# A change to a kernel

A Trainium2 kernel in raw Bass. Each change is traced through the code before it is run; then its result is given, and at the end why.

## The inputs

From the reference program:

~~~python
kernel_name = 'mk_adaln_attn_ffn_d1_seqx_r8_23c13e'
~~~

The reference program's inputs, by name, type and shape:

~~~text
x: float32 [32, 32, 256]
cond_2048: float32 [32, 256]
L0_cond_ada_w: float32 [256, 1536]
L0_cond_ada_b: float32 [1536]
L0_cond_qkv_w: float32 [256, 6144]
L0_cond_qkv_b: float32 [6144]
L0_cond_out_w: float32 [2048, 256]
L0_cond_out_b: float32 [256]
L0_cond_ffn_w1: float32 [256, 1024]
L0_cond_ffn_b1: float32 [1024]
L0_cond_ffn_w2: float32 [1024, 256]
L0_cond_ffn_b2: float32 [256]
L0_attn_Wz: float32 [256, 256]
L0_attn_bz: float32 [256]
L0_attn_Wn: float32 [256, 256]
L0_attn_bn: float32 [256]
L0_cond2_coupling: float32 [256, 256]
L0_cond2_bias: float32 [256]
L0_ffn_Wr: float32 [16, 256]
L0_ffn_br: float32 [16]
L0_ffn_W1: float32 [1024, 256]
L0_ffn_W2: float32 [256, 1024]
~~~

## The kernel

This version passes the check below. Parts that the changes do not touch are left out, as marked.

~~~python
from contextlib import ExitStack
import concourse.bass as bass
from concourse import mybir
ALU = mybir.AluOpType
ACT = mybir.ActivationFunctionType
F32 = mybir.dt.float32
F16 = mybir.dt.float16
BF16 = mybir.dt.bfloat16
AX_X = mybir.AxisListType.X
P = 128
B, T, D = 32, 32, 256
N = B * T
KB = D // P
H, DH = 16, 128
QUAD = 4
NQUAD = H // QUAD
HALF = N // 2
NH = N // HALF
G = N // P
NB4 = P // T
MLP = 4 * D
MB = MLP // P
NBLK, TOPK = 16, 4
# ... lines 24 to 26 left out
UNROLL = 4
STAGE_H = (0.5 * DT, 0.5 * DT, DT, DT / 6.0)
BIG = 3.0e38
# ... lines 30 to 48 left out
NBANK = 5
USE_PROJ = [0, 10, 16, 22]
USE_V = [4, 5, 6, 7, 8, 9, 14, 15]
USE_PV = [20, 26, 30, 35]
USE_OUT = [[28, 29, 32, 37], [33, 34, 38, 39]]
USES_PER_PASS = 40
# ... lines 55 to 60 stand in the diff
            return ctx.enter_context(nc.sbuf_tensor(name, shape, dt))
        def sem(name):
            return ctx.enter_context(nc.semaphore(name))
        bank = [ctx.enter_context(nc.psum_tensor(f"bank{i}", [P, 512], F32)) for i in range(NBANK)]
        score = ctx.enter_context(nc.psum_tensor("score", [P, 2, 512], F32))
        spare = ctx.enter_context(nc.psum_tensor("spare", [P, 512], F32))
        x_sb = sb("x_sb", [P, KB, N])
        cond_sb = sb("cond_sb", [P, KB, B])
        adaw_sb = sb("adaw_sb", [P, KB, 6 * D])
        vec = sb("vec", [P, NVEC])
        br_sb = sb("br_sb", [P, NBLK])
# ... lines 72 to 81 left out
        wr_sb = sb("wr_sb", [P, KB, NBLK])
# ... lines 83 to 85 left out
        ident = sb("ident", [P, P], BF16)
        ada = sb("ada", [P, 6, KB, B])
# ... lines 88 to 93 left out
        eps_log = sb("eps_log", [P, 1])
        x1 = sb("x1", [P, KB, N])
        big = sb("big", [P, 2 * 4096])
# ... lines 97 to 103 stand in the diff
        pairs_sb = adaw_sb[:].rearrange("p k n -> p (k n)").bitcast(F16)
        wqk_pair = pairs_sb[:, 0:2048].rearrange("p (r c n) -> p r c n", r=2, c=2)
        wv_pair = pairs_sb[:, 2048:4096].rearrange("p (c k n) -> p c k n", c=2, k=KB)
        wo_pair = pairs_sb[:, 4096:6144].rearrange("p (c j n) -> p c j n", c=2, j=QUAD)
        pass_b = sb("pass_b", [P, 3, QUAD])
        smax = sb("smax", [P, G])
        ssum = sb("ssum", [P, G])
        srec = sb("srec", [P, G])
        sc = sb("sc", [P, G, T])
        pe_ = sb("pe_", [P, G, T])
# ... lines 114 to 127 left out
        za = sb("za", [P, HALF])
        zb = square[:, 1]
        f1_pair = wqk_sb[:].rearrange("p j k w d -> p (j k w d)").bitcast(F16).rearrange("p (c n) -> p c n", c=2)
# ... lines 131 to 137 stand in the diff
        square_of = ((square[:, 0], square[:, 1]), (npos[:], za[:]))
        drive = sb("drive", [P, KB, N])
        drive_pair = sb("drive_pair", [P, 2, T, KB * B], F16)
        c2_shifted = sb("c2_shifted", [P, KB])
        scaled_eye = sb("scaled_eye", [P, P], F16)
        qs = sb("qs", [P, 3, KB, B])
        ps = sb("ps", [P, KB * B])
        pscaled = sb("pscaled", [P, 5, KB * B])
        q_group = sb("q_group", [P, KB, UNROLL, B])
        q_flat = q_group[:].rearrange("p k t b -> p k (t b)")
        th16 = sb("th16", [P, KB * B], F16)
        th32 = sb("th32", [P, KB * B])
        thlo = sb("thlo", [P, KB * B], F16)
        sq = sb("sq", [P, KB * B])
        cub = sb("cub", [P, KB * B])
        base = sb("base", [P, KB * B])
        lin = sb("lin", [P, 3, KB * B])
        pacc = sb("pacc", [P, KB * B])
# ... lines 156 to 166 stand in the diff
            return vec[:, a:b] if j is None else vec[:, a + j:a + j + 1]
        x_loaded = [sem(f"x_loaded{h}") for h in range(NH)]
        small_loaded = sem("small_loaded")
# ... lines 170 to 185 left out
        full = [sem(f"full{i}") for i in range(NBANK)]
# ... lines 187 to 218 left out
        clip_ready = sem("clip_ready")
        p_scaled = sem("p_scaled")
        q_high_ready = sem("q_high_ready")
# ... lines 222 to 253 stand in the diff
            return start * (USES_PER_PASS // NBANK) + use // NBANK + 1
        NPAR = USES_PER_PASS // NBANK
        NSPLIT = len(SPLIT_ORDER)
        def split_arrays(kind, part):
            if kind == "qk":
                return wqk_sb[:, part].rearrange("p k w d -> p (k w d)"), wqk_pair[:, part % 2]
            if kind == "v":
                return wv_sb[:, part], wv_pair[:, :, part]
            o = slice(part * QUAD // 2, (part + 1) * QUAD // 2)
            return wo_sb[:, o].rearrange("p j n -> p (j n)"), wo_pair[:, :, o].rearrange("p c j n -> p c (j n)")
        def mlp_arrays(t):
# ... lines 265 to 268 left out
            hi, lo = ((f1_pair[:, 0], f1_pair[:, 1]), f2_parts, (w2_pair[:, 0], w2_pair[:, 1]),
                      (w1_pair[:, 0], w1_pair[:, 1]))[f]
            return w, hi[:, s], lo[:, s]
        class Own:
            def __init__(self, eng, semaphore):
                self.eng, self.sem, self.n, self.base = eng, semaphore, 0, 0
            def step(self, ins):
                ins.then_inc(self.sem, 1)
# ... lines 277 to 297 stand in the diff
        def _(sp):
            for h in range(NH):
                s = slice(h * HALF, (h + 1) * HALF)
                sp.dma_start(x_sb[:, :, s], xT[:, :, s]).then_inc(x_loaded[h], 16)
            for j in range(QUAD):
                sp.dma_start(wqk_sb[:, j], wqk[j]).then_inc(qk_loaded[j], 16)
            sp.dma_start(wv_sb[:], wv[0]).then_inc(v_loaded, 16)
            sp.dma_start(wo_sb[:], wo[:, 0:QUAD]).then_inc(o_loaded, 16)
            for dst, src in ((br_sb, br), (f1_sb, ffn_w1), (f2_sb, ffn_w2), (wz_sb, wzT), (wn_sb, wnT),
                             (coup_sb, coupT), (wr_sb, wrT), (w1_sb, w1T), (w2_sb, w2T)):
                sp.dma_start(dst[:], src).then_inc(late_loaded, 16)
            with sp.Fori(0, NQUAD - 1) as i:
                for t, (kind, part) in enumerate(SPLIT_ORDER):
                    if (kind, part) in (("v", 0), ("o", 0)):
                        continue
                    sp.wait_ge(split_ready, i * NSPLIT + t + 1)
                    if kind == "qk":
                        sp.dma_start(wqk_sb[:, part],
                                     wqk[bass.ds(i * QUAD + QUAD + part, 1)].rearrange("a p k w d -> (a p) k w d")
                                     ).then_inc(qk_loaded[part], 16)
                    elif kind == "v":
                        sp.dma_start(wv_sb[:], wv[bass.ds(i + 1, 1)].rearrange("a p k n -> (a p) k n")
# ... lines 320 to 333 stand in the diff
            nc.gpsimd.memset(ones[:], 1.0 / D).then_inc(ones_ready, 1)
            own.step(nc.gpsimd.memset(ident[:], 0.0))
            own.wait()
            nc.gpsimd.affine_select(out=ident[:], in_=ident[:], compare_op=ALU.not_equal, fill=1.0, base=0,
                                    pattern=[[-1, P]], channel_multiplier=1).then_inc(ident_ready, 1)
            own.step(nc.gpsimd.memset(ptx[:], 0.0))
            own.step(nc.gpsimd.memset(wscale[:], WSCALE))
            own.step(nc.gpsimd.memset(scaled_eye[:], 0.0))
            own.wait()
# ... lines 343 to 345 left out
            with pool.Fori(0, NQUAD) as i:
                def scale(t):
                    kind, part = SPLIT_ORDER[t]
                    loaded = {"qk": qk_loaded[part % QUAD], "v": v_loaded, "o": o_loaded}[kind]
                    w, _ = split_arrays(kind, part)
                    pool.wait_ge(loaded, i * 16 + 16)
                    nc.gpsimd.tensor_tensor(w, w, wscale[:], ALU.mult).then_inc(scaled_ready, 1)
                def split(t):
                    w, pair = split_arrays(*SPLIT_ORDER[t])
                    pool.wait_ge(w_high_ready, i * NSPLIT + t + 1)
                    nc.gpsimd.tensor_tensor(pair[:, 1], w, pair[:, 0], ALU.subtract).then_inc(split_ready, 1)
# ... lines 357 to 376 left out
            for parts in (range(0, 8), range(8, 16)):
                for t in parts:
                    w, _, _ = mlp_arrays(t)
                    nc.gpsimd.tensor_tensor(w, w, wscale[:], ALU.mult).then_inc(mlp_scaled, 1)
                for t in parts:
                    w, high_part, low_part = mlp_arrays(t)
                    pool.wait_ge(mlp_high_ready, t + 1)
                    nc.gpsimd.tensor_tensor(low_part, w, high_part, ALU.subtract).then_inc(mlp_split, 1)
            pool.wait_ge(mlp_split, 16)
        @block.scalar
        def _(act):
# ... lines 388 to 421 left out
            with act.Fori(0, NQUAD) as i:
                def high(use, dst, bias=None):
                    act.wait_ge(full[bank_of(use)], i * NPAR + count_of(use))
                    src = bank[bank_of(use)][:]
                    if bias is None:
                        ins = nc.scalar.activation(dst, src, ACT.Copy)
                    else:
                        ins = nc.scalar.activation(dst, src, ACT.Identity, bias=bias)
# ... lines 430 to 498 left out
            def empty(use, dst, func, bias=0.0, scale=1.0):
                act.wait_ge(full[bank_of(use)], count_of(use))
                nc.scalar.activation(dst, bank[bank_of(use)][:], func, bias=bias, scale=scale
                                     ).then_inc(free[bank_of(use)], 1)
            def mlp_high(t):
                w, high_part, _ = mlp_arrays(t)
                act.wait_ge(mlp_scaled, t + 1)
                nc.scalar.activation(high_part, w, ACT.Copy).then_inc(mlp_high_ready, 1)
# ... lines 507 to 511 left out
            for h in range(NH):
                logs(NH + h)
                own.wait()
# ... lines 515 to 518 left out
            for h in range(NH):
                for m in range(MB):
# ... lines 521 to 527 left out
                    act.wait_ge(free[bank_of(use)], count_of(use) + 1)
# ... lines 529 to 541 left out
            for h in range(NH):
                for ob in range(KB):
# ... lines 544 to 546 left out
                    empty(use, tz_of[n % 2], ACT.Tanh, bias=hb[:, ob:ob + 1], scale=0.5)
# ... lines 548 to 551 left out
                    nc.scalar.activation(tn[:], nneg, ACT.Tanh, scale=0.5).then_inc(tn_ready, 1)
                    n += 1
            drive_bias(n - 1)
            ROWS = recovery_rows()
# ... lines 556 to 561 stand in the diff
                    act.wait_ge(q_ready, i * (4 * UNROLL) + n + 1)
                    src = (qs[:, s - 1] if s else qn[:]).rearrange("p k b -> p (k b)")
                    nc.scalar.activation(th16[:], src, ACT.Tanh).then_inc(th16_ready, 1)
                    nc.scalar.activation(th32[:], src, ACT.Tanh).then_inc(th32_ready, 1)
                    if s == 0:
                        act.wait_ge(p_ready, i * UNROLL + u + 1)
                        for j in range(4):
                            scale_p(j)
                    if s == 1:
                        scale_p(4)
# ... lines 572 to 605 stand in the diff
                return nc.tensor.matmul(dst, lhsT, rhs, start=start, stop=stop, **kw)
            def parts3(dst, a, b):
                return sum3(dst, ((a, b),))
            def sum3(dst, operands, start=True, stop=True):
                for n, (a, b) in enumerate(operands):
                    mm(dst, a[:, 0], b[:, 0], start and n == 0, False)
                    mm(dst, a[:, 0], b[:, 1], False, False)
                    last = mm(dst, a[:, 1], b[:, 0], False, stop and n == len(operands) - 1)
                return last
            def mean_of(src, n):
                h = n % NH
                for k in range(KB):
                    last = mm(score[:, h], ones[:], src[:, k, h * HALF:(h + 1) * HALF], k == 0, k == KB - 1)
                last.then_inc(mean_ready, 1)
            def var_of(n):
                for k in range(KB):
                    pe.wait_ge(square_ready, n * KB + k + 1)
                    last = mm(var_bank(n), ones[:], square_of[n % NH][k], k == 0, k == KB - 1)
                last.then_inc(var_ready, 1)
# ... lines 625 to 631 left out
            for c in range(6 * KB):
                for k in range(KB):
                    last = mm(bank[0][:, c * B:(c + 1) * B], adaw_sb[:, k, c * P:(c + 1) * P], cond_sb[:, k],
                              k == 0, k == KB - 1)
            last.then_inc(ada_summed, 1)
            pe.wait_ge(x1_ready, NH)
            with pe.Fori(0, NQUAD) as i:
                def fill(use):
                    pe.wait_ge(free[bank_of(use)], i * NPAR + count_of(use))
                    return bank[bank_of(use)]
                def taken(use):
                    pe.wait_ge(free[bank_of(use)], i * NPAR + count_of(use) + 1)
                def project(j):
                    pe.wait_ge(split_ready, i * NSPLIT + SPLIT_ORDER.index(("qk", j)) + 1)
                    weights = wqk_pair[:, j % 2].rearrange("p c (k w d) -> p c k w d", k=KB, w=2)
                    for h in range(NH):
                        for w in range(2):
                            use = USE_PROJ[j] + h * 2 + w
                            dst = fill(use)
                            sum3(dst[:], [(weights[:, :, k, w], x1_pair[:, :, k, h * HALF:(h + 1) * HALF])
                                          for k in range(KB)]).then_inc(full[bank_of(use)], 1)
                def scores(j):
# ... lines 654 to 657 left out
                    for g in range(G):
                        q, k = (qk_sb[:, j % 2, w, :, g * P:(g + 1) * P] for w in range(2))
                        last = parts3(score[:, g // 4, (g % 4) * P:(g % 4 + 1) * P], q, k)
                    last.then_inc(scores_ready, 1)
                def values(*gs):
                    if gs[0] == 0:
                        pe.wait_ge(split_ready, i * NSPLIT + SPLIT_ORDER.index(("v", 1)) + 1)
# ... lines 665 to 669 left out
                def mix(j):
# ... lines 671 to 674 left out
                    for h in range(NH):
                        use = USE_PV[j] + h
                        dst = fill(use)
                        for g in range(4 * h, 4 * h + 4):
                            last = parts3(dst[:, (g % 4) * P:(g % 4 + 1) * P], v_sb[:, g, :, j * DH:(j + 1) * DH],
                                          ptx[:, :, g])
                        last.then_inc(full[bank_of(use)], 1)
                def out_project(pair, c, js):
                    use = USE_OUT[pair][c]
                    h, ob = c // KB, c % KB
                    first, end = js[0] == 2 * pair, js[-1] == 2 * pair + 1
# ... lines 686 to 692 left out
                    last = sum3(dst[:], [(wo_pair[:, :, j, ob * P:(ob + 1) * P], ao_pair[:, j, :, h * HALF:(h + 1) * HALF])
# ... lines 694 to 721 left out
            def fill(use):
                pe.wait_ge(free[bank_of(use)], count_of(use))
                return bank[bank_of(use)]
            def product(use, weights, rhs, nk):
                dst = fill(use)
                for k in range(nk):
                    last = mm(dst[:], weights(k), rhs(k), k == 0, k == nk - 1)
                last.then_inc(full[bank_of(use)], 1)
# ... lines 730 to 735 left out
            def hidden_layer(h):
# ... lines 737 to 740 left out
                for m in range(MB):
                    dst = fill(USE_F1[h] + m)
                    sum3(dst[:], [(weights[:, :, k, m * P:(m + 1) * P], x1_pair[:, :, k, h * HALF:(h + 1) * HALF])
                                  for k in range(KB)]).then_inc(full[bank_of(USE_F1[h] + m)], 1)
            def output_layer(h):
# ... lines 746 to 748 left out
                for m in range(MB):
                    pe.wait_ge(hid_low_ready, h * MB + m + 1)
                    for ob in range(KB):
                        s = slice(m * D + ob * P, m * D + (ob + 1) * P)
                        hi, lo = (hid_pair[:, m, c, h * HALF:(h + 1) * HALF] for c in range(2))
                        mm(dst[ob][:], f2_parts[0][:, s], hi, m == 0, False)
                        mm(dst[ob][:], f2_parts[0][:, s], lo, False, False)
                        last = mm(dst[ob][:], f2_parts[1][:, s], hi, False, m == MB - 1)
                        if m == MB - 1:
                            last.then_inc(full[bank_of(USE_F2[h] + ob)], 1)
# ... lines 759 to 769 left out
            gates(1)
            def hidden(part):
# ... lines 772 to 780 stand in the diff
            with pe.Fori(0, T // UNROLL) as i:
                for n in range(4 * UNROLL):
                    dst = score[:, n % 2]
                    for c in range(2):
                        mm(dst[:, 0:KB * B], scaled_eye[:],
                           drive_pair[:, c, bass.ds(i * UNROLL + n // 4, 1)].rearrange("p a n -> p (a n)"), c == 0, False,
                           skip_group_check=True)
                    pe.wait_ge(th16_ready, i * (4 * UNROLL) + n + 1)
                    for parts, src, ready in ((coup_parts, th16, None), (coup_parts[0:1], thlo, lo_ready)):
                        if ready is not None:
                            pe.wait_ge(ready, i * (4 * UNROLL) + n + 1)
                        for part in parts:
                            for ob in range(KB):
                                for k in range(KB):
# ... lines 795 to 851 stand in the diff
            V = nc.vector
# ... lines 853 to 859 stand in the diff
            def tok(ap):
                return ap.rearrange("p (b t) -> p b t", t=T)
            def centre(src, n):
                h = n % NH
                dve.wait_ge(mean_ready, n + 1)
                for k in range(KB):
                    V.tensor_tensor(centred_of[h][k], src[:, k, h * HALF:(h + 1) * HALF], score[:, h], ALU.subtract
                                    ).then_inc(centred_ready, 1)
            def normalised(n, dst):
# ... lines 869 to 872 left out
                own.wait()
                own.step(V.scalar_tensor_tensor(newton, newton, -0.5, var[:, h], ALU.mult, ALU.mult))
                own.wait()
                own.step(V.scalar_tensor_tensor(rstd[:, h], newton, 1.5, rstd[:, h], ALU.add, ALU.mult))
                own.wait()
                for k in range(KB):
                    own.step(V.tensor_tensor(dst[:, k, s], centred_of[h][k], rstd[:, h], ALU.mult))
            def modulate(n, shift, scale, dst, apart=False):
                h = n % NH
                s = slice(h * HALF, (h + 1) * HALF)
                own.wait()
                for k in range(KB):
                    own.step(V.tensor_tensor(tok(dst[:, k, s]), tok(dst[:, k, s]), mod(scale, k, h), ALU.mult))
                own.wait()
                for k in range(KB):
                    last = V.tensor_tensor(tok(dst[:, k, s]), tok(dst[:, k, s]), mod(shift, k, h), ALU.add)
                    if apart:
                        last.then_inc(normed, 1)
                    elif k < KB - 1:
                        own.step(last)
                if apart:
                    for k in range(KB):
                        dve.wait_ge(x1_high_ready, n * KB + k + 1)
                        last = V.tensor_tensor(x1_pair[:, 1, k, s], dst[:, k, s], x1_pair[:, 0, k, s], ALU.subtract)
                        if k < KB - 1:
                            own.step(last)
                last.then_inc(x1_ready, 1)
# ... lines 900 to 911 left out
            own.wait()
# ... lines 913 to 916 left out
            own.wait()
# ... lines 918 to 920 left out
            with dve.Fori(0, NQUAD) as i:
# ... lines 922 to 927 left out
                def low(use, hi, lo, bias=None):
                    pairs[0] += 1
                    dve.wait_ge(high_ready, i * PAIRS + pairs[0])
                    if bias is None:
                        ins = V.tensor_tensor(lo, bank[bank_of(use)][:], hi, ALU.subtract)
                    else:
                        ins = V.scalar_tensor_tensor(lo, bank[bank_of(use)][:], bias, hi, ALU.add, ALU.subtract)
                    ins.then_inc(free[bank_of(use)], 1)
                def low_proj(j, k):
                    h, w = k // 2, k % 2
                    hi, lo = (qk_sb[:, j % 2, w, c, h * HALF:(h + 1) * HALF] for c in range(2))
# ... lines 939 to 1022 left out
            def wait_full(use):
                dve.wait_ge(full[bank_of(use)], count_of(use))
# ... lines 1025 to 1067 left out
            def drive_lows(n):
                h, ob = n // KB, n % KB
                at = slice(ob * B + h * (B // NH), ob * B + (h + 1) * (B // NH))
# ... lines 1071 to 1076 left out
            V.tensor_scalar(ps[:], cond_sb[:].rearrange("p k b -> p (k b)"), PSHIFT, None, ALU.subtract).then_inc(p_ready, 1)
            own.step(V.tensor_scalar(c2_shifted[:], v_("c2_b"), PSHIFT, None, ALU.subtract))
            own.wait()
# ... lines 1080 to 1082 left out
            own.wait()
            own.step(V.tensor_copy(coup_parts[0][:], coup_rest[:]))
            own.wait()
            own.step(V.tensor_tensor(coup_parts[1][:], coup_rest[:], coup_parts[0][:], ALU.subtract))
            own.wait()
            V.tensor_scalar(hb[:], v_("bz"), 0.5, None, ALU.mult).then_inc(coup_ready, 1)
            bias2 = sq[:].rearrange("p (k b) -> p k b", k=KB)
            own.step(V.tensor_tensor(bias2, ada[:, GATE2], v_("ffn_b2").unsqueeze(2).broadcast_to([P, KB, B]), ALU.mult))
            own.wait()
# ... lines 1092 to 1094 left out
            own.wait()
            residual(0)
            hidden_lows(1)
            dve.wait_ge(hid_low_ready, NH * MB)
# ... lines 1099 to 1111 left out
            def low(t, s):
                dve.wait_ge(th32_ready, 4 * t + s + 1)
                V.tensor_tensor(thlo[:], th32[:], th16[:], ALU.subtract).then_inc(lo_ready, 1)
            def stage(t, s, own_q, q, linear, ready, second=None, third=None, late=False):
# ... lines 1116 to 1121 left out
                cubed = mark(stt(kb(cub[:]), kb(sq[:]), -3.0 - 3.0 * own_q / STAGE_H[s], q, ALU.add, ALU.mult))
                if not late:
                    low(t, s)
                ready()
                dve.wait_ge(dve_step, cubed)
# ... lines 1127 to 1138 stand in the diff
                    dve.wait_ge(logits_done, t // UNROLL + 1)
                    dve.wait_ge(q_low_ready, KB * (t // UNROLL + 1))
                V.tensor_scalar(q_group[:, :, (t - 1) % UNROLL], qn[:], CLAMP, -CLAMP, ALU.min, ALU.max
                                ).then_inc(q_clipped, 1)
            def split_q(n, k):
                dve.wait_ge(q_high_ready, n + 1)
                V.tensor_tensor(q_low[:, k], q_flat[:, k], q_high[:, k], ALU.subtract).then_inc(q_low_ready, 1)
            summed = None
            for t in range(T):
# ... lines 1148 to 1173 left out
                dve.wait_ge(q_clipped, t + 1)
# ... lines 1175 to 1185 left out
                add_p(q0, ROWS[4][1])
                dve.wait_ge(q_ready, 4 * t + 4)
                stage(t, 3, 1.0 / 3.0, q3, lin[:, 2], lambda: dve.wait_ge(dve_step, lined[2]),
# ... lines 1189 to 1243 stand in the diff
    from concourse.bass_utils import run_bass_kernel_spmd
    a = {k: np.asarray(v) for k, v in inputs.items()}
    def rows(w, *shape):
        return w.reshape(-1, P, *w.shape[1:]).swapaxes(0, 1).reshape(P, -1, *(shape or w.shape[1:]))
    def column(v):
        return v.reshape(-1, P).T
    qkv = a["L0_cond_qkv_w"].reshape(KB, P, 3, H, DH)
    arrays = {
        "xT": rows(a["x"].transpose(2, 0, 1).reshape(D, N)),
# ... lines 1253 to 1278 left out
~~~

## The check

Each version is built for the chip and then run in the instruction-level simulator with its race detector on. The run must end, and the outputs must be finite and agree with the reference within bounds. A version can fail by a data race, a semaphore race, a deadlock, NaN or inf, wrong values, a read of memory that it has not written, or a refusal by the build. The simulator fills memory that was never written with NaN and refuses most reads of bytes that still belong to an earlier tile.

## Change 1, to the kernel above

~~~diff
--- before.py
+++ after.py
@@ -55,6 +55,7 @@
 CSCALE = 64.0
 SPLIT_ORDER = [("qk", 0), ("v", 0), ("v", 1), ("qk", 1), ("qk", 2), ("o", 0), ("o", 1), ("qk", 3)]
 WSCALE = 16.0
+DROP = -2.0 ** 24
 def build(nc, xT, condT, ada_w, vecs, br, wqk, wv, wo, ffn_w1, ffn_w2, wzT, wnT, coupT, wrT, w1T, w2T, out):
     with ExitStack() as ctx:
         def sb(name, shape, dt=F32):
@@ -97,7 +98,6 @@
         qk_sb = big[:, 0:4096].bitcast(F16).rearrange("p (r w c n) -> p r w c n", r=2, w=2, c=2)
         v_sb = big[:, 4096:8192].bitcast(F16).rearrange("p (g c n) -> p g c n", g=G, c=2)
         hid = big[:, :].rearrange("p (m n) -> p m n", m=MB)
-        hid_of = big[:, :].rearrange("p (s m n) -> p s m n", s=G, m=MB)
         ao_sb = sb("ao_sb", [P, QUAD, N])
         ao_pair = ao_sb[:].rearrange("p j n -> p (j n)").bitcast(F16).rearrange("p (j c n) -> p j c n", j=QUAD, c=2)
         x1_pair = x1[:].rearrange("p k n -> p (k n)").bitcast(F16).rearrange("p (c k n) -> p c k n", c=2, k=KB)
@@ -131,7 +131,8 @@
         f2_parts = (wv_sb[:].rearrange("p k n -> p (k n)").bitcast(F16), wo_sb[:].rearrange("p j n -> p (j n)").bitcast(F16))
         w1_pair = f2_sb[:].rearrange("p m n -> p (m n)").bitcast(F16).rearrange("p (c n) -> p c n", c=2)
         w2_pair = f1_sb[:].rearrange("p k n -> p (k n)").bitcast(F16).rearrange("p (c n) -> p c n", c=2)
-        masked_pair = big[:, :].bitcast(F16).rearrange("p (s m c n) -> p s m c n", s=G, m=MB, c=2)
+        h_half = big[:, 0:MB * P].rearrange("p (a n) -> p a n", a=2)
+        h_pair = big[:, MB * P:2 * MB * P].bitcast(F16).rearrange("p (c m n) -> p c m n", c=2, m=MB)
         hid_pair = big[:, :].bitcast(F16).rearrange("p (m c n) -> p m c n", m=MB, c=2)
         gelu_of = (npos[:], za[:])
         centred_of = ((centred[:, 0], centred[:, 1]), (nn_[:], tn[:]))
@@ -156,11 +157,10 @@
         qn = sb("qn", [P, KB, B])
         q_high = sb("q_high", [P, KB, P], F16)
         q_low = sb("q_low", [P, KB, P], F16)
-        lg = sb("lg", [P, G, NBLK + TOPK])
-        top8 = sb("top8", [P, G, 8])
-        lgr = sb("lgr", [P, G, NBLK + TOPK])
-        mask = sb("mask", [P, G, NBLK], BF16)
-        maskx = ao_sb[:].rearrange("p j n -> p (j n)").bitcast(BF16).rearrange("p (g n) -> p g n", g=G)
+        lg = sb("lg", [P, NBLK + TOPK])
+        top8 = sb("top8", [P, 8])
+        lgr = sb("lgr", [P, NBLK + TOPK])
+        dropped = sb("dropped", [P, NBLK], BF16)
         osb = x1
         def v_(name, j=None):
             a, b = VEC[name]
@@ -222,32 +222,32 @@
         q_low_ready = sem("q_low_ready")
         q_clipped = sem("q_clipped")
         logits_done = sem("logits_done")
+        topk_step = sem("topk_step")
+        dropped_ready = sem("dropped_ready")
+        hidden_full = sem("hidden_full")
+        h_ready = sem("h_ready")
+        h_high_ready = sem("h_high_ready")
+        h_low_ready = sem("h_low_ready")
+        out_full = sem("out_full")
         th16_ready = sem("th16_ready")
         th32_ready = sem("th32_ready")
         lo_ready = sem("lo_ready")
         coupled = sem("coupled")
         p_ready = sem("p_ready")
-        logits_ready = sem("logits_ready")
-        chosen = sem("chosen")
-        mask_ready = sem("mask_ready")
-        act_mask_ready = sem("act_mask_ready")
-        maskb_ready = sem("maskb_ready")
-        hidden_ready = sem("hidden_ready")
-        masked = sem("masked")
-        masked_high_ready = sem("masked_high_ready")
-        gelu_ready = sem("gelu_ready")
-        h_ready = sem("h_ready")
         out_ready = sem("out_ready")
         stored = sem("stored")
         AFTER = NQUAD * USES_PER_PASS
         USE_F1 = [AFTER, AFTER + MB + KB]
         USE_GRU = [AFTER + 2 * MB + KB, AFTER + 2 * (MB + KB) + 2 * KB]
         USE_F2 = [AFTER + MB, AFTER + 2 * MB + KB + 2 * KB]
-        USE_G2 = [AFTER + 2 * (MB + KB) + 2 * KB * NH + KB * h for h in range(NH)]
-        LAST = [(slice(G // 2, G), list(range(G // 2 - 1, G - 1))), (slice(0, G // 2), [G - 1, *range(G // 2 - 1)])]
-        HIDDEN_AT = {n: range(5 * (n - 4), min(5 * (n - 3), 6 * MB)) for n in range(4, 14)}
-        GELU_AT = (10, 15)
-        LOGITS_FROM, LOGITS_AT = 1, 6
+        HID = [("hidden", part) for part in range(6 * MB)]
+        MASK = [("mask", m) for m in range(MB)]
+        W2 = [("out", part) for part in range(6 * MB)]
+        FILL = {0: W2[35:42], 1: [("logits", 0)], 2: [("logits", 1)], 3: W2[42:48], 4: HID[0:7], 5: HID[7:14],
+                6: HID[14:21], 7: HID[21:24] + MASK[0:4], 8: HID[24:32], 9: HID[32:40], 10: HID[40:48],
+                11: MASK[4:8] + W2[0:3], 12: W2[3:11], 13: W2[11:19], 14: W2[19:27], 15: W2[27:35]}
+        GELU_AT, HIGH_AT = (8, 12), (9, 13)
+        LOW_AT = {10: 0, 11: 1, 12: 2, 13: 3, 14: 4, 15: 5, 0: 6, 1: 7}
         def bank_of(use):
             return use % NBANK
         def count_of(use, start=0):
@@ -277,21 +277,8 @@
                 self.n += 1
             def wait(self):
                 self.eng.wait_ge(self.sem, self.base + self.n)
-        def runs(groups):
-            out_runs, first = [], 0
-            for n in range(1, len(groups) + 1):
-                if n == len(groups) or groups[n] != groups[n - 1] + 1:
-                    out_runs.append((groups[first], groups[n - 1] + 1))
-                    first = n
-            return out_runs
         def var_bank(n):
             return spare[:] if n % NH == 0 else score[:, 0]
-        DVE_EXPANDS, ACT_EXPANDS, ACT_EXPANDS_LATE = (4, 5), (6, 7), {1: 0, 3: 1, 4: 2, 5: 3}
-        def mask_of(g):
-            return (maskx[:, g].rearrange("p (c r) -> p c r", c=NBLK),
-                    mask[:, g].unsqueeze(2).broadcast_to([P, NBLK, MLP // NBLK]))
-        def mask_bank(n):
-            return (spare[:], score[:, 0], score[:, 1])[n % 3]
         s8 = score[:].rearrange("p a (g s) -> p (a g) s", g=4)
         block = ctx.enter_context(nc.Block())
         @block.sync
@@ -320,14 +307,10 @@
                                      ).then_inc(v_loaded, 16)
                     else:
                         sp.dma_start(wo_sb[:], wo[:, bass.ds(i * QUAD + QUAD, QUAD)]).then_inc(o_loaded, 16)
-            n = 0
-            for _, groups in LAST:
-                for ob in range(KB):
-                    for a, b in runs(groups):
-                        n += 1
-                        sp.wait_ge(out_ready, n)
-                        sp.dma_start(out[:, ob, a * P:b * P], osb[:, ob, a * P:b * P]).then_inc(stored, 16)
-            sp.wait_ge(stored, 16 * n)
+            for g in range(G):
+                sp.wait_ge(out_ready, KB * (g + 1))
+                sp.dma_start(out[:, :, g * P:(g + 1) * P], osb[:, :, g * P:(g + 1) * P]).then_inc(stored, 16)
+            sp.wait_ge(stored, 16 * G)
         @block.gpsimd
         def _(pool):
             own = Own(pool, pool_step)
@@ -556,6 +539,11 @@
             PSCALE = [-h * row[0] for h, row in zip(STAGE_H, ROWS)] + [ROWS[4][0]]
             def scale_p(j):
                 nc.scalar.activation(pscaled[:, j], ps[:], ACT.Copy, scale=PSCALE[j]).then_inc(p_scaled, 1)
+            def gelu(half):
+                nc.scalar.activation(h_half[:, half], bank[half][:], ACT.Gelu, scale=1.0 / WSCALE).then_inc(h_ready, 1)
+            def high_half(half):
+                nc.scalar.activation(h_pair[:, 0, 4 * half:4 * half + 4].rearrange("p m n -> p (m n)"), h_half[:, half],
+                                     ACT.Copy).then_inc(h_high_ready, 1)
             with act.Fori(0, T // UNROLL) as i:
                 for u, s in ((u, s) for u in range(UNROLL) for s in range(4)):
                     n = 4 * u + s
@@ -572,34 +560,21 @@
                     if n == 1:
                         act.wait_ge(q_clipped, i * UNROLL + 1)
                         nc.scalar.activation(q_high[:], q_flat, ACT.Copy).then_inc(q_high_ready, 1)
-                    if n == LOGITS_AT:
-                        nc.scalar.activation(lg[:, bass.ds(i, 1), 0:NBLK].rearrange("p a c -> p (a c)"),
-                                             spare[:, 0:NBLK], ACT.Copy)
                     if n in GELU_AT:
                         half = GELU_AT.index(n)
-                        nc.scalar.activation(
-                            hid_of[:, bass.ds(i, 1), half * 4:(half + 1) * 4].rearrange("p a m n -> p (a m n)"),
-                            bank[half][:], ACT.Gelu, scale=1.0 / WSCALE)
+                        act.wait_ge(hidden_full, i * 2 + half + 1)
+                        gelu(half)
+                    if n in HIGH_AT:
+                        half = HIGH_AT.index(n)
+                        act.wait_ge(h_ready, i * 2 + half + 1)
+                        high_half(half)
             act.wait_ge(q_clipped, T + 1)
             nc.scalar.activation(q_high[:], q_flat, ACT.Copy).then_inc(q_high_ready, 1)
-            def last_gelu(half):
-                act.wait_ge(hidden_ready, half + 1)
-                nc.scalar.activation(hid_of[:, 0, half * 4:(half + 1) * 4].rearrange("p m n -> p (m n)"), bank[half][:],
-                                     ACT.Gelu, scale=1.0 / WSCALE).then_inc(gelu_ready, 1)
-            act.wait_ge(chosen, 1)
-            for g in ACT_EXPANDS:
-                nc.scalar.activation(*mask_of(g), ACT.Copy).then_inc(act_mask_ready, 1)
-            last_gelu(0)
-            for h, (places, groups) in enumerate(LAST):
-                for m in range(MB):
-                    n = h * MB + m
-                    act.wait_ge(masked, n + 1)
-                    nc.scalar.activation(masked_pair[:, places, m, 0], gelu_of[n % 2].rearrange("p (g n) -> p g n", n=P),
-                                         ACT.Copy).then_inc(masked_high_ready, 1)
-                    if n == 2:
-                        last_gelu(1)
-                    if n in ACT_EXPANDS_LATE:
-                        nc.scalar.activation(*mask_of(ACT_EXPANDS_LATE[n]), ACT.Copy).then_inc(act_mask_ready, 1)
+            for half in range(2):
+                act.wait_ge(hidden_full, 2 * (T // UNROLL) + half + 1)
+                gelu(half)
+                act.wait_ge(h_ready, 2 * (T // UNROLL) + half + 1)
+                high_half(half)
         @block.tensor
         def _(pe):
             def mm(dst, lhsT, rhs, start, stop, **kw):
@@ -772,9 +747,27 @@
                 m, k, c = part // 6, part % 6 // 3, part % 3
                 w = w1_pair[:, c // 2, k * MLP + m * P:k * MLP + (m + 1) * P]
                 return mm(bank[m // 4][:, m % 4 * P:(m % 4 + 1) * P], w, (q_low if c == 1 else q_high)[:, k],
-                          part % 6 == 0, part % 6 == 5)
-            def logits(q, k):
-                return mm(spare[:, 0:NBLK], q[:, k], wr_sb[:, k], k == 0, k == KB - 1)
+                          part % 6 == 0, False, skip_group_check=True)
+            def drop(m):
+                block_size = MLP // NBLK
+                for j in range(P // block_size):
+                    block = m * P // block_size + j
+                    last = mm(bank[m // 4][j * block_size:(j + 1) * block_size, m % 4 * P:(m % 4 + 1) * P],
+                              dropped[:, block:block + 1].broadcast_to([P, block_size]), ident[:], False, True,
+                              tile_position=(0, j * block_size), skip_group_check=True)
+                if m % 4 == 3:
+                    last.then_inc(hidden_full, 1)
+            def second_layer(part):
+                m, ob, c = part // 6, part % 6 // 3, part % 3
+                at = m * D + ob * P
+                last = mm(bank[2 + ob][:, 0:P], w2_pair[:, c // 2, at:at + P], h_pair[:, c % 2, m],
+                          m == 0 and c == 0, m == MB - 1 and c == 2, skip_group_check=True)
+                if part == 6 * MB - 1:
+                    last.then_inc(out_full, 1)
+            def logits(k):
+                last = mm(spare[:, 0:NBLK], q_flat[:, k], wr_sb[:, k], k == 0, k == KB - 1)
+                if k == KB - 1:
+                    last.then_inc(logits_done, 1)
             pe.wait_ge(mlp_split, 16)
             pe.wait_ge(eye_ready, 1)
             pe.wait_ge(drive_low, KB * NH)
@@ -795,57 +788,45 @@
                                     last = mm(dst[:, ob * B:(ob + 1) * B], part[:, k, ob * P:(ob + 1) * P],
                                               src[:, k * B:(k + 1) * B], False, False, skip_group_check=True)
                     last.then_inc(coupled, 1)
-                    if n in (LOGITS_FROM, LOGITS_FROM + 1):
-                        if n == LOGITS_FROM:
-                            pe.wait_ge(q_clipped, i * UNROLL + 1)
-                        last = logits(q_flat, n - LOGITS_FROM)
-                        if n > LOGITS_FROM:
-                            last.then_inc(logits_done, 1)
-                    if n in HIDDEN_AT:
-                        if n == min(HIDDEN_AT):
-                            pe.wait_ge(q_low_ready, i * KB + KB)
-                        for part in HIDDEN_AT[n]:
+                    for what, part in FILL[n]:
+                        if what == "logits":
+                            if part == 0:
+                                pe.wait_ge(q_clipped, i * UNROLL + 1)
+                            logits(part)
+                        elif what == "hidden":
+                            if part == 0:
+                                pe.wait_ge(q_low_ready, i * KB + KB)
                             hidden(part)
+                        elif what == "mask":
+                            if part == 0:
+                                pe.wait_ge(dropped_ready, i + 1)
+                            drop(part)
+                        else:
+                            if part % 6 == 0:
+                                m = part // 6
+                                pe.wait_ge(h_low_ready, i * MB + (m + 3 if n > 3 else m - 5))
+                            second_layer(part)
             pe.wait_ge(q_clipped, T + 1)
-            logits(q_flat, 0)
-            logits(q_flat, 1).then_inc(logits_ready, 1)
-            def last_hidden(half):
-                for part in range(24 * half, 24 * half + 24):
-                    last = hidden(part)
-                last.then_inc(hidden_ready, 1)
-            pe.wait_ge(q_low_ready, KB * (T // UNROLL + 1))
-            last_hidden(0)
-            def masks(h, m):
-                n = h * MB + m
-                places, groups = LAST[h]
-                if n == 0:
-                    pe.wait_ge(mask_ready, len(DVE_EXPANDS))
-                if m == 0:
-                    pe.wait_ge(act_mask_ready, len(ACT_EXPANDS) + h * len(ACT_EXPANDS_LATE))
-                if n >= 3:
-                    pe.wait_ge(masked, n - 2)
-                for g in range(len(groups)):
-                    last = mm(mask_bank(n)[:, g * P:(g + 1) * P], maskx[:, places.start + g, m * P:(m + 1) * P],
-                              ident[:], True, True)
-                last.then_inc(maskb_ready, 1)
-            for m in range(3):
-                masks(0, m)
-            last_hidden(1)
-            for h, (places, groups) in enumerate(LAST):
-                dst = [fill(USE_G2[h] + ob) for ob in range(KB)]
-                for k in range(MB):
-                    pe.wait_ge(h_ready, h * MB + k + 1)
-                    for ob in range(KB):
-                        s = slice(k * D + ob * P, k * D + (ob + 1) * P)
-                        hi, lo = (masked_pair[:, places, k, c] for c in range(2))
-                        mm(dst[ob][:], w2_pair[:, 0, s], hi, k == 0, False)
-                        mm(dst[ob][:], w2_pair[:, 0, s], lo, False, False)
-                        last = mm(dst[ob][:], w2_pair[:, 1, s], hi, False, k == MB - 1)
-                        if k == MB - 1:
-                            last.then_inc(full[bank_of(USE_G2[h] + ob)], 1)
-                    n = h * MB + k + 3
-                    if n < NH * MB:
-                        masks(n // MB, n % MB)
+            logits(0)
+            logits(1)
+            last_iter = T // UNROLL
+            for part in range(FILL[0][0][1], 6 * MB):
+                if part % 6 == 0:
+                    pe.wait_ge(h_low_ready, last_iter * MB + part // 6 - 5)
+                second_layer(part)
+            pe.wait_ge(q_low_ready, last_iter * KB + KB)
+            for part in range(6 * MB):
+                hidden(part)
+                if part % 24 == 23:
+                    if part < 24:
+                        pe.wait_ge(dropped_ready, last_iter + 1)
+                    for m in range(part // 24 * 4, part // 24 * 4 + 4):
+                        drop(m)
+            pe.wait_ge(out_ready, KB * (G - 1))
+            for part in range(6 * MB):
+                if part % 6 == 0:
+                    pe.wait_ge(h_low_ready, last_iter * MB + part // 6 + 3)
+                second_layer(part)
         @block.vector
         def _(dve):
             own = Own(dve, dve_step)
@@ -853,7 +834,7 @@
             for b in range(NBANK):
                 V.memset(sq[:, b:b + 1], 0.0).then_inc(free[b], 1)
             V.memset(eps[:], LN_EPS).then_inc(eps_ready, 1)
-            own.step(V.memset(lg[:, :, NBLK:], BIG))
+            own.step(V.memset(lg[:, NBLK:], BIG))
             def mod(c, k, h):
                 nb = HALF // T
                 return ada[:, c, k, h * nb:(h + 1) * nb].unsqueeze(2).broadcast_to([P, nb, T])
@@ -1127,12 +1108,47 @@
                 based = mark(stt(base[:], cub[:], -STAGE_H[s] / 3.0, linear, ALU.mult, ALU.add))
                 if third:
                     third()
-                if t % UNROLL == 0 and s >= 2:
-                    split_q(t // UNROLL, s - 2)
+                group_work(t // UNROLL, 4 * (t % UNROLL) + s)
                 dve.wait_ge(dve_step, based)
                 dve.wait_ge(coupled, 4 * t + s + 1)
                 stt(qs[:, s] if s < 3 else qn[:], kb(score[:, s % 2, 0:KB * B]), STAGE_H[s] / CSCALE, kb(base[:]),
                     ALU.mult, ALU.add).then_inc(q_ready, 1)
+            def top_k(n, step):
+                if step == 0:
+                    dve.wait_ge(logits_done, n + 1)
+                    ins = V.tensor_tensor(lg[:, 0:NBLK], spare[:, 0:NBLK], br_sb[:], ALU.add)
+                else:
+                    dve.wait_ge(topk_step, 3 * n + step)
+                    if step == 1:
+                        ins = V.max(top8[:], lg[:])
+                    elif step == 2:
+                        ins = V.match_replace(lgr[:], top8[:], lg[:], -BIG)
+                    else:
+                        V.tensor_scalar(dropped[:], lgr[:, 0:NBLK], -BIG, DROP, ALU.not_equal, ALU.mult
+                                        ).then_inc(dropped_ready, 1)
+                        return
+                ins.then_inc(topk_step, 1)
+            def split_h(n, m):
+                if n or m < 6:
+                    dve.wait_ge(h_high_ready, 2 * n + m // 4 + 1 if m < 6 else 2 * n)
+                V.tensor_tensor(h_pair[:, 1, m], h_half[:, m // 4, m % 4 * P:(m % 4 + 1) * P], h_pair[:, 0, m],
+                                ALU.subtract).then_inc(h_low_ready, 1)
+            def put_out(g, ob):
+                if ob == 0:
+                    dve.wait_ge(out_full, g + 2)
+                V.scalar_tensor_tensor(osb[:, ob, g * P:(g + 1) * P].rearrange("p (t b) -> p t b", b=B),
+                                       bank[2 + ob][:, 0:P].rearrange("p (t b) -> p t b", b=B), 1.0 / WSCALE,
+                                       drive[:, ob].rearrange("p (b t) -> p t b", t=T)[:, g * UNROLL:(g + 1) * UNROLL],
+                                       ALU.mult, ALU.add).then_inc(out_ready, 1)
+            def group_work(n, at):
+                if at in (2, 3):
+                    split_q(n, at - 2)
+                elif at in (4, 5, 6, 7):
+                    top_k(n, at - 4)
+                elif at in (8, 9) and n >= 2:
+                    put_out(n - 2, at - 8)
+                elif at in LOW_AT:
+                    split_h(n, LOW_AT[at])
             def clip_q(t):
                 dve.wait_ge(q_ready, 4 * t + 1)
                 if t % UNROLL == 1:
@@ -1189,55 +1205,23 @@
                       second=lambda: add_p(q1, ROWS[4][2]),
                       third=lambda: add_p(q2, ROWS[4][3]))
                 summed = added[0]
+            n = T // UNROLL
             clip_q(T)
+            for m in (6, 7):
+                split_h(n, m)
             for k in range(KB):
-                split_q(T // UNROLL, k)
-            dve.wait_ge(logits_ready, 1)
-            own.step(V.tensor_copy(lg[:, 0, 0:NBLK], spare[:, 0:NBLK]))
-            own.wait()
-            own.step(V.tensor_tensor(lg[:, :, 0:NBLK], lg[:, :, 0:NBLK],
-                                     br_sb[:].unsqueeze(1).broadcast_to([P, G, NBLK]), ALU.add))
-            own.wait()
-            for g in range(G):
-                own.step(V.max(top8[:, g], lg[:, g]))
-            own.wait()
-            for g in range(G):
-                own.step(V.match_replace(lgr[:, g], top8[:, g], lg[:, g], -BIG))
-            own.wait()
-            V.tensor_scalar(mask[:], lgr[:, :, 0:NBLK], -BIG, None, ALU.is_equal).then_inc(chosen, 1)
-            dve.wait_ge(chosen, 1)
-            for g in DVE_EXPANDS:
-                V.tensor_copy(*mask_of(g)).then_inc(mask_ready, 1)
-            for h, (places, groups) in enumerate(LAST):
-                if G - 1 in groups:
-                    dve.wait_ge(gelu_ready, 2)
-                def low_part(m):
-                    n = h * MB + m
-                    dve.wait_ge(masked_high_ready, n + 1)
-                    V.tensor_tensor(masked_pair[:, places, m, 1], gelu_of[n % 2].rearrange("p (g n) -> p g n", n=P),
-                                    masked_pair[:, places, m, 0], ALU.subtract).then_inc(h_ready, 1)
-                for m in range(MB):
-                    n = h * MB + m
-                    dve.wait_ge(maskb_ready, n + 1)
-                    if n >= 2:
-                        dve.wait_ge(h_ready, n - 1)
-                    V.tensor_tensor(gelu_of[n % 2].rearrange("p (g n) -> p g n", n=P), hid_of[:, places, m],
-                                    mask_bank(n).rearrange("p (g n) -> p g n", n=P), ALU.mult).then_inc(masked, 1)
-                    if m:
-                        low_part(m - 1)
-                low_part(MB - 1)
-            for h, (places, groups) in enumerate(LAST):
-                for ob in range(KB):
-                    use = USE_G2[h] + ob
-                    wait_full(use)
-                    at = 0
-                    for a, b in runs(groups):
-                        V.scalar_tensor_tensor(osb[:, ob, a * P:b * P].rearrange("p (t b) -> p t b", b=B),
-                                        bank[bank_of(use)][:, at * P:(at + b - a) * P].rearrange(
-                                            "p (t b) -> p t b", b=B), 1.0 / WSCALE,
-                                        drive[:, ob].rearrange("p (b t) -> p t b", t=T)[:, a * UNROLL:b * UNROLL],
-                                        ALU.mult, ALU.add).then_inc(out_ready, 1)
-                        at += b - a
+                split_q(n, k)
+            for step in range(4):
+                top_k(n, step)
+            for ob in range(KB):
+                put_out(n - 2, ob)
+            for m in range(MB):
+                if m < 6:
+                    split_h(n, m)
+                else:
+                    split_h(n + 1, m)
+            for ob in range(KB):
+                put_out(n - 1, ob)
 def kernel(**inputs):
     import numpy as np
     import concourse.bacc as bacc
~~~

### Trace

1. Diff in order.
- Constants and buffers: `DROP`. `hid_of` and `masked_pair` give way to `h_half` (`big` columns 0-1023) and `h_pair` (1024-2047 as F16). `lg`, `top8`, `lgr` and `dropped` shrink to one group.
- Semaphores: new `topk_step`, `dropped_ready`, `hidden_full`, `h_high_ready`, `h_low_ready`, `out_full`; mask and `chosen` ones go. New schedules `FILL`, `GELU_AT`, `HIGH_AT`, `LOW_AT`.
- sync: one store per group on `out_ready`.
- ACT: `gelu`, `high_half` in the loop and the tail.
- PE: `hidden` stays open; `drop`, `second_layer` (banks 2, 3) and `logits` follow `FILL`, then a tail.
- DVE: `top_k`, `split_h`, `put_out`, `group_work`, then a tail.

2. Which group does iteration i serve? PE waits `q_clipped, i * UNROLL + 1`; the tail waits `T + 1` and serves the last group, 7. So iteration 0 is a dummy and iteration i serves group i-1. Layer 2 of that group runs parts 0-34 at n=11..15 and parts 35-47 at n=0 and 3 of the next iteration.

3. Iteration 0 runs parts 35-47 and `split_h(0, 6)` on old bytes of `big`. Are they unwritten? `hid_pair` covers all 8192 columns, and DVE passed `dve.wait_ge(hid_low_ready, NH * MB)`. Columns 512-1023 are its low halves for m=0, which viewed as fp32 are tiny; `h_pair` falls on m=1. The dummy result is finite, and part 0 at n=11 restarts each output bank.

4. Counts of `h_low_ready`: each iteration gives 2 at at=0,1 and 6 at at=10..15, so 8. Iteration 0, n=0, part 36 waits for 1, met at at=0; n=3, part 42 waits for 2. At n=11 part 0 waits i*8+3, met at at=10; n=15 part 30 (m=5) waits i*8+8, met at at=15. `coupled` is issued before each fill, so DVE is not held by the PE wait. No cycle there.

5. ACT: `gelu(0)` at n=8 waits `hidden_full` 2i+1, raised by `drop(3)` at n=7; `gelu(1)` at n=12 waits 2i+2, raised at n=11. `drop(0)` waits `dropped_ready` i+1, made at at=7 before that step's `coupled` wait. Bank 0 is rewritten at n=4 of the next trip behind a later `th16_ready` from the same strict-FIFO engine, so that read is closed.

6. Operands of `drop`: stationary `dropped[:, block:block + 1]` broadcast to 64 columns, moving `ident`, both BF16; outputs start at partition 0 or 64, matching `tile_position=(0, j * block_size)`. The shapes agree: 64 output rows by 128 tokens. The four `BIG` pads leave four real entries in the top 8, and `not_equal` times `DROP` marks the rest.

7. Does `drop` add to the hidden sum? `hidden` passes `part % 6 == 0` as start for each m, with m=0..3 all in bank 0. In the Trainium skill's PSUM page, the first-matmul flag clears the written bits of the whole 2 KiB bank over the written quadrants. Parts 0, 6, 12 and 18 all start before `MASK[0:4]` runs. Part 18 therefore clears the bits of columns for m=0..2. `drop(0)`, with start False, then overwrites the finished sum with 0 or `DROP`. Only m=3 and m=7 add. Kept blocks of the other m become gelu(0): a wrong-values fault, finite, with no error of its own.

8. `put_out` waits `out_full, g + 2`. How many increments precede group g? Part 47 raises it once per iteration, iteration 0 included: after n=3 of iteration i the count is i+1. Group g finishes in iteration g+2, so its increment is number g+3. For g=0 at iteration 2, the wait asks for 2, already met after iteration 1. The wait is one short.

9. Is the loop still ordered? At at=8 DVE has already waited for step 7's `coupled`. Part 47 at n=3 was issued before step 7's matmuls, and the skill's TensorE page says matmuls complete in program order. So the loop reads for g=0..5 are ordered by `coupled`. The following part 0 at n=11 comes behind `q_ready` and `th16_ready`, after `put_out` at 8 and 9. The short wait does no harm inside the loop.

10. Tail, g=6. Eight iterations leave `out_full` at 8. PE runs `logits(0)`, `logits(1)`, then parts 35-47, making it 9. DVE runs `top_k(8, 0)` after `logits_done` 9, three more steps, then `put_out(6, 0)`, waiting for 8: already met. `logits_done` precedes parts 35-47 in PE order, and no later DVE wait is on PE. The read of `bank[2][:, 0:P]` is thus unordered with parts 36-38 and 42-44, and bank 3 likewise.

11. Tail, g=7. PE passes `out_ready` 14, then runs all 48 parts; the parts of m=7 wait for `h_low_ready` 64+10=74. DVE raises 74 with `split_h(9, 7)` and goes at once to `put_out(7, 0)`, waiting for 9, which the first tail pass gave. The six matmuls of m=7 into banks 2 and 3 start only after that same 74. DVE reads bank 2 while PE writes it, on practically any timing. The tenth increment is waited for by nobody. This is certain to be unordered, in the same bytes and bank.

12. Remaining tail accesses: tail `hidden` into banks 0 and 1 waits `q_low_ready` 18, which follows `q_high_ready` 9, issued by ACT after its last loop `gelu`. `h_half` half 1 is read by `split_h(8, 6)` and `split_h(8, 7)` before `split_q`, so the tail gelu is behind it. `high_half(0)` writes m=0..3 only after PE has left parts 35-47. The sync waits, 2(g+1), match two increments per group.

13. Ranking: the overwrite in step 7 shows only in the final comparison. The tail reads in steps 10 and 11 are unordered on every schedule and are met while the run goes on, under the race detector. The forecast is a data race between DVE `put_out` and PE `second_layer` on banks 2 and 3, with wrong values as the next most likely report.

Verdict before the run: it fails with a data race (chance of passing: 4 in 100).

### Result

The version failed with a data race.

~~~text
PsumBankConflict: PSUM bank conflict (core 0): DVE READ(bank2) and the earlier PE WRITE(bank2) both use PSUM bank 2, partitions 0-31, and nothing orders them: the earlier instruction is PE instruction #4500 and engine DVE is only synchronized with PE instructions through #4490.
Prior Instruction I-2199 :  PE Matmult out=[dt.float32@bank2_set:[[512, 128], [1, 128]]] in=[dt.float16@big_set+2944:[[16384, 128], [1, 128]], dt.float16@f1_sb_set+3840:[[4096, 128], [1, 128]]] start_tensor_calc=False stop_tensor_calc=True tile_size=(128, 128) tile_position=(0, 0) 
Current Instruction I-5470 : DVE TensorScalarPtr wait:S[out_full]>=8 out=[dt.float32@x1_set+768:[[2048, 128], [1, 128]]] in=[dt.float32@bank2_set:[[512, 128], [1, 128]], 0.0625, dt.float32@drive_set+24:[[2048, 128], [1, 4], [32, 32]]] op0=AluOpType.mult reverse0=False op1=AluOpType.add reverse1=False apply_transpose=False is_tensor_scalar_addr=False is_scalar_tensor_tensor=True is_tensor_tensor_scan=False negate_second_output=False  update:S[out_ready]++1
~~~

## Trying a fix

Steps 8, 10 and 11 found it: `put_out(6, 0)` waits `out_full`>=8, so DVE, synchronized only through PE #4490, reads bank2 beside tail part 44, PE #4500. The wait needs `g + 3`. Step 7's cleared written bits are mended too: one start per bank.

~~~diff
--- before.py
+++ after.py
@@ -748,5 +748,5 @@
                 w = w1_pair[:, c // 2, k * MLP + m * P:k * MLP + (m + 1) * P]
                 return mm(bank[m // 4][:, m % 4 * P:(m % 4 + 1) * P], w, (q_low if c == 1 else q_high)[:, k],
-                          part % 6 == 0, False, skip_group_check=True)
+                          part % 24 == 0, False, skip_group_check=True)
             def drop(m):
                 block_size = MLP // NBLK
@@ -1136,5 +1136,5 @@
             def put_out(g, ob):
                 if ob == 0:
-                    dve.wait_ge(out_full, g + 2)
+                    dve.wait_ge(out_full, g + 3)
                 V.scalar_tensor_tensor(osb[:, ob, g * P:(g + 1) * P].rearrange("p (t b) -> p t b", b=B),
                                        bank[2 + ob][:, 0:P].rearrange("p (t b) -> p t b", b=B), 1.0 / WSCALE,
~~~

Groups 6 and 7 now wait for 9 and 10, given by part 47 of the two tail passes, and DVE has issued every `split_h` those passes need, so no cycle arises. Parts 0 and 24 alone clear banks 0 and 1; the other m overwrite on clear bits, and `drop` adds. The risk is a value fault that the race hid, or a written-bit region narrower in the simulator than a bank; both look small. Chance of passing: 87 in 100.

The patched version passed the check.

With the one wait line mended, which serves groups 6 and 7 in the tail, the race is gone, and the output comparison passes; the patched version was not run on a chip. The patch cures both faults: each tail read of banks 2 and 3 now follows its own group's `out_full` increment, and `drop` adds to the hidden sum. It gives up no part of the change. The two hunks passed together, so no run tested either alone.

## Why change 1 failed

`put_out(g)` must be ordered after part 47 of its own group. In the loop `coupled` does this, but in the tail only the wait on `out_full` can, so it must count that group's increment. The count comes from the code: part 47 raises the semaphore once per iteration, iteration 0 included, and group g finishes in iteration g+2, which makes group g's increment number g+3. Before the change, `wait_full(use)` guarded each output bank.

The second rule: a start clears the written bits of the whole bank in the quadrants it writes, so no other sum may start there between a sum's first matmul and the last one that is to add to it. Before the change nothing added to a finished hidden sum.

A chip would be harmed: the Trainium skill's PSUM page says that such an overlap raises a collision error and the read returns wrong data, and a read merely too early would take a partial sum.

The trace in hindsight. The forecast of a data race was right, and steps 8, 10 and 11 hold. One clause is false: step 3 says that part 0 at n=11 restarts each output bank, but part 0 restarts only bank 2, and part 3 (m=0, ob=1, c=0) at n=12 restarts bank 3. The forecast does not rest on it. The result also fits step 9, since no loop read for groups 0 to 5 was reported first. Step 11, the same fault for group 7, was not reached. The second fault, in step 7, was executed in the loop, but the run stopped before the outputs were compared. The patched version lacks it and passes, though no run shows the wrong values that step 7 predicts. Step 3's finite dummy output rests on values, yet neither run stopped on it.

To carry over. When a software pipeline runs a dummy first iteration that still increments a completion semaphore, recount the consumer's wait against that extra increment, above all in the tail, where the loop's other waits no longer cover a short count.
